# A change to a kernel

A Trainium2 kernel in raw Bass. Each change is traced through the code before it is run; then its result is given, and at the end why.

## The inputs

The reference program's inputs, by name, type and shape:

~~~text
x: float32 [128, 32, 256]
itok_B_1_198: int32 [128]
itok_Bx257_0_4111: int32 [128, 257]
itok_B_37_3939: int32 [128]
itok_B_0_7: int32 [128]
fside_8xS_0: float32 [8, 32]
L0_cond_weights: float32 [200, 32, 32]
L1_cond_Wq: float32 [256, 256]
L1_cond_Wk: float32 [128, 256]
L1_cond_Wv: float32 [128, 256]
L1_cond_Wo: float32 [256, 256]
L1_cond_q_norm_scale: float32 [32]
L1_cond_k_norm_scale: float32 [32]
L1_cond_k_blocks: float32 [4112, 4, 16, 32]
L1_cond_v_blocks: float32 [4112, 4, 16, 32]
L2_cond_weights: float32 [8, 32, 32]
L3_cond_weights: float32 [8, 32, 32]
~~~

## The kernel

This version passes the check below. Parts that the changes do not touch are left out, as marked.

~~~python
import math
from contextlib import ExitStack
import numpy as np
import concourse.bass as bass
from concourse import mybir
F32 = mybir.dt.float32
I32 = mybir.dt.int32
ALU = mybir.AluOpType
ACT = mybir.ActivationFunctionType
AX = mybir.AxisListType
P = 128
B, T, D = 128, 32, 256
H, G, HD = 8, 4, 32
GSZ = H // G
BLOCK, WINDOW = 16, 128
SUBJ = 8
EPS = 1e-6
TB = P // T
NT = B // TB
SPAN = WINDOW // BLOCK
NI = 3
SLOTS = SPAN + NI
JH = (SLOTS + 1) // 2
WS = 2 * JH
GB = 8
NG = B // GB
WP = GB * WS
WPX = (2 * GB - 1) * JH + 8
KEYS = WS * BLOCK
BE = G * BLOCK * HD
FAR = 1.0e6
MASKED = 2.0 ** 100
HEADS = H + G
QK = HEADS * HD
QKV = QK + G * HD
C_ID, C_BM, C_KAP, C_INV, C_IOTA, C_ITEM = 0, 128, 132, 132 + KEYS, 148 + KEYS, 148 + KEYS + 388
C_END = C_ITEM + NI
# ... lines 38 to 51 left out
def wait(eng, sem, value):
    if not isinstance(value, int) or value > 0:
        eng.wait_ge(sem, value)
# ... lines 55 to 58 left out
def build(nc, x, conditions, tables, kv_lens, subjects, bias, w0, w2, w2t, w3, wqkv, wo, q_scale, k_scale,
          k_cache, v_cache, consts, out):
    NBLK = tables.shape[1]
    NCACHE = k_cache.shape[0]
    ctx = ExitStack()
    with ctx:
        def sb(name, shape, dt=F32):
            return ctx.enter_context(nc.sbuf_tensor(name, shape, dt))
        def sem(name):
            return ctx.enter_context(nc.semaphore(name))
        d_w = [nc.dram_tensor(f"d_w{k}", (B, T * T), F32).ap() for k in range(2)]
        d_w23 = nc.dram_tensor("d_w23", (SUBJ, T * T), F32).ap()
        d_item = nc.dram_tensor("d_item", (B, NI), F32).ap()
        d_m1 = nc.dram_tensor("d_m1", (P, P), F32).ap()
        d_m2 = nc.dram_tensor("d_m2", (P, P), F32).ap()
        d_win = nc.dram_tensor("d_win", (2, B, WS), F32).ap()
        new_rows = nc.dram_tensor("new_rows", (B * NI * BLOCK, 2 * G * HD), F32).ap()
        patched = [nc.dram_tensor(f"patched_{k}", (B * NI, BE), F32).ap() for k in "kv"]
        xall = sb("xall", [P, NT, D])
        qt = sb("qt", [P, NT, TB, GSZ, T])
        wc = [sb(f"wc{k}", [P, NT, T]) for k in range(2)]
        xmix = [sb(f"xmix{k}", [P, T * T]) for k in range(2)]
        wsubj = sb("wsubj", [T, 4, SUBJ, T])
        wqkv_sb = sb("wqkv_sb", [P, 2, QKV])
        wo_sb = sb("wo_sb", [P, GSZ, D])
        cst = sb("cst", [P, C_END])
# ... lines 85 to 91 stand in the diff
        wini = sb("wini", [P, 2, NG], I32)
        bounds = sb("bounds", [P, B // 2, 3])
        rowi = sb("rowi", [P, 4], I32)
        blki = sb("blki", [P, 2, 2], I32)
        arena = sb("arena", [P, 4, 2, BE])
# ... lines 97 to 100 left out
        ident = cst[:, C_ID:C_ID + P]
# ... lines 102 to 104 left out
        def iota(n, first=0):
            return cst[:, C_IOTA + first:C_IOTA + first + n]
        WORK = 10240
        work = sb("work", [P, WORK])
# ... lines 109 to 137 stand in the diff
        sq = [cut(QK) for _ in range(2)]
        qn = [cut(QK) for _ in range(2)]
        qg = [cut(QK) for _ in range(2)]
        ra = [cut(QK) for _ in range(2)]
        rb = [cut(QK) for _ in range(2)]
        qkvr = [cut(QKV) for _ in range(4)]
        st = [cut(3 * HEADS) for _ in range(2)]
        at[0] = 0
# ... lines 146 to 154 left out
        x2 = [cut(D) for _ in range(2)]
        x4 = [cut(D) for _ in range(2)]
# ... lines 157 to 160 left out
        kv_i, f_i, s_i, sub_i, con_i = (smalli[:, k:k + 1] for k in range(5))
        blk_i = smalli[:, 8:8 + NI]
        kv_f, f_f, s_f, f32_f, low_f = (small[:, k:k + 1] for k in range(5))
        eps_c = small[:, 5:6]
        sidx = small[:, 8:8 + SLOTS]
        blk = small[:, 24:24 + SLOTS]
        rep = small[:, 40:40 + SLOTS]
        hit = small[:, 56:56 + SLOTS]
        base = small[:, 72:72 + NI]
        fmask = small[:, 80:96]
        cov = small[:, 96:144]
        wins = small[:, 144:192]
        keep = small[:, 192:240]
        cell = small[:, 240:288]
        ft = small[:, 288:320]
        tmp48 = small[:, 320:368]
        miss = small[:, 368:368 + SLOTS]
# ... lines 178 to 195 stand in the diff
            "qk_ready", "q_transposed", "qt_ready"))
        s_scat = [sem(f"rows_scattered{k}") for k in range(4)]
        s_stage = [sem(f"new_rows_loaded{k}") for k in range(2)]
        s_addk, s_addv, s_patched = sem("k_patched"), sem("v_patched"), sem("patched_stored")
        s_old = [sem(f"old_blocks_loaded{k}") for k in range(2)]
# ... lines 201 to 208 left out
        s_x2, s_l2, s_x4 = (sem(n) for n in ("x2_ready", "mix23_done", "x4_ready"))
# ... lines 210 to 215 left out
        psw = [ps[7][:, 256:512], ps[7][:, 0:256]]
        xv = x.rearrange("(n b) c t -> (b c) n t", b=TB)
        outv = out.rearrange("(n b) c t -> n (b c) t", b=TB)
        mixv = [d.rearrange("(n b) (c d) -> (b c) n d", b=TB, c=T) for d in d_w]
        rowsv = new_rows.rearrange("(b s o) e -> s b o e", s=NI, o=BLOCK)
        patchedv = [d.rearrange("(b s) e -> s b e", s=NI) for d in patched]
        cachev = [c.rearrange("n g o d -> n (g o d)") for c in (k_cache, v_cache)]
# ... lines 223 to 242 left out
        def window_columns(bank):
            a = bank[:, 0:4 * WPX].rearrange("p (o m) -> p o m", o=4)
            lap = a[:, :, 0:8].unsqueeze(1).broadcast_to([P, 2 * GB, 4, 8])
            return bass.AP(tensor=lap.tensor, offset=lap.offset, ap=[lap.ap[0], [JH, 2 * GB], lap.ap[2], lap.ap[3]])
# ... lines 247 to 298 stand in the diff
                    sp.wait_ge(s_addk, w - 1)
                    sp.wait_ge(s_addv, w - 1)
                sp.dma_start(stage[:, w % 2], rowsv[s][:, 8 * h:8 * h + 8, :]).then_inc(s_stage[w % 2], 16)
# ... lines 302 to 304 left out
            def b_slot(i, c):
# ... lines 306 to 312 left out
                if c % 4 == 1:
                    n, b = 4 * i + (c - 9) // 4, ((c - 9) // 4) % 2
                    if valid(n, NT):
                        wait_first(sp, s_x4, n + 1, s_passed[1])
                        sp.dma_start(outv[n], x4[b]).then_inc(s_out[b], 16)
            run_b(sp, b_slot)
            for k in range(2):
# ... lines 320 to 346 stand in the diff
                                        bmask.unsqueeze(2).broadcast_to([P, TB, T]), ALU.mult).then_inc(sm, 1)
            def a_slot(i, c):
                k = A_UN * i + c - 4
# ... lines 350 to 364 stand in the diff
                    expand(wbd[(c + 1) % 2], wc[0][:, k, :], s_wbd)
# ... lines 366 to 373 stand in the diff
                    pool.indirect_dma_start(out=new_rows,
# ... lines 375 to 384 stand in the diff
                for c in range(A_UN):
                    a_slot(i, c)
            for n in range(NT - A_UN, NT + 6):
                a_slot(n // A_UN, n % A_UN)
# ... lines 389 to 395 stand in the diff
            def b_slot(i, c):
                if c % GB == 0:
                    g, par = 2 * i + c // GB + 2, (c // GB) % 2
                    if valid(g, NG):
# ... lines 400 to 405 left out
                        for k in range(2):
                            pool.indirect_dma_start(out=arena[0:WP, par, k], out_offset=None, in_=cachev[k],
                                                    in_offset=bass.IndirectOffsetOnAxis(ap=blki[0:WP, par, 0:1], axis=0),
                                                    bounds_check=NCACHE - 1, oob_is_err=False).then_inc(s_old[par], 16)
                if c % GB == 2:
                    g, par = 2 * i + c // GB + 2, (c // GB) % 2
                    if valid(g, NG):
                        wait_first(pool, s_old[par], 32 * (i + 2), s_passed[0])
                        for k in range(2):
                            pool.indirect_dma_start(out=arena[0:WP, par, k], out_offset=None, in_=patched[k],
                                                    in_offset=bass.IndirectOffsetOnAxis(ap=blki[0:WP, par, 1:2], axis=0),
                                                    bounds_check=B * NI - 1, oob_is_err=False).then_inc(s_win[par], 16)
                if c % GB == 1:
                    g, par = 2 * i + c // GB + 1, (c // GB + 1) % 2
                    if valid(g, NG):
# ... lines 421 to 423 left out
                        nc.gpsimd.tensor_copy(qs[par], qt[:, bass.ds(2 * g, 2)].rearrange("p n b h t -> p (n b h t)")).then_inc(s_qs, 1)
                if c % 4 == 0:
                    n, par = 4 * i + c // 4 - 1, (c // 4 - 1) % 2
                    if valid(n, NT):
# ... lines 428 to 433 stand in the diff
        @block.vector
        def _(dve):
            v = nc.vector
            steps = [0]
            def link(ins):
                steps[0] += 1
                ins.then_inc(s_dve, 1)
                dve.wait_ge(s_dve, steps[0])
            dve.wait_ge(s_kv, 16)
            dve.wait_ge(s_cst, 16)
            v.tensor_scalar(f_i, kv_i, BLOCK - 1, None, ALU.bitwise_and)
            link(v.tensor_scalar(s_i, kv_i, int(math.log2(BLOCK)), None, ALU.arith_shift_right))
# ... lines 446 to 453 stand in the diff
                link(v.scalar_tensor_tensor(pick, iota(NBLK), sidx[:, j:j + 1], tab_f, ALU.is_equal, ALU.mult,
                                            accum_out=blk[:, j:j + 1]))
# ... lines 456 to 521 stand in the diff
            c2 = float(np.float32(math.floor((2 * math.pi - c1) * 2.0 ** 21) / 2.0 ** 21))
            c3 = float(np.float32(2 * math.pi - c1 - c2))
            link(v.tensor_scalar(turn, ang, 1.0 / (2 * math.pi), magic, ALU.mult, ALU.add))
            link(v.tensor_scalar(turn, turn, magic, None, ALU.subtract))
            for cc in (c1, c2, c3):
                link(v.scalar_tensor_tensor(ang, turn, -cc, ang, ALU.mult, ALU.add))
            lim = 3.1415925
            link(v.tensor_scalar(ang, ang, -lim, lim, ALU.max, ALU.min))
# ... lines 530 to 548 stand in the diff
                    wait(dve, s_xc, k - 1)
                    v.tensor_tensor(x1s[c % 2], psl[c % 2][:, 0:D], xall[:, k, :], ALU.add).then_inc(s_x1, 1)
                k = A_UN * i + c - 3
                b = (c - 3) % 2
                if valid(k, NT):
                    dve.wait_ge(s_sq, k + 1)
                    v.tensor_reduce(st[b][:, 0:HEADS], sq[b].rearrange("p (h d) -> p h d", d=HD), AX.X, ALU.add).then_inc(s_ss, 1)
                k = A_UN * i + c - 4
# ... lines 557 to 576 stand in the diff
                    dve.wait_ge(s_st, k + 1)
                    v.reciprocal(st[b][:, 2 * HEADS:3 * HEADS], st[b][:, HEADS:2 * HEADS]).then_inc(s_rc, 1)
                    dve.wait_ge(s_rc, k + 1)
                    wait(dve, s_qg, k - 1)
# ... lines 581 to 589 left out
            for n in range(NT - A_UN, NT + 6):
                a_slot(n // A_UN, n % A_UN)
# ... lines 592 to 597 stand in the diff
            def b_slot(i, c):
                U = 16 * i + c + 1
# ... lines 600 to 625 left out
                if c % 4 == 0:
                    n, b = 4 * i + c // 4 - 1, (c // 4 - 1) % 2
                    if valid(n, NT):
# ... lines 629 to 631 left out
                        for e in range(2):
                            r = slice(64 * e, 64 * e + 64)
                            v.tensor_tensor(on[b][r].rearrange("p (g d) -> p g d", g=2 * G),
                                            pso[r].rearrange("p (g e d) -> p g e d", g=2 * G, e=2)[:, :, e],
                                            rinv[b][r].unsqueeze(2).broadcast_to([64, 2 * G, HD]), ALU.mult).then_inc(s_on, 1)
                if c % 4 == 0:
                    n, b = 4 * i + (c - 8) // 4, ((c - 8) // 4) % 2
# ... lines 639 to 645 stand in the diff
                        def bound(q, k):
                            return bounds[:, bass.ds(2 * n + q, 1), k:k + 1].rearrange("p a k -> p (a k)")
                        wait(dve, s_mk, 2 * n)
                        for q in range(2):
                            v.tensor_scalar(mska[:, q], kappa, bound(q, 0), bound(q, 2), ALU.max, ALU.subtract).then_inc(s_ma, 1)
# ... lines 651 to 655 left out
                if c % 4 == 2:
                    n, b = 4 * i + (c - 6) // 4, ((c - 6) // 4) % 2
                    if valid(n, NT):
                        dve.wait_ge(s_wo, n + 1)
                        wait(dve, s_x4, n - 1)
                        wait(dve, s_l2, n - 1)
                        v.tensor_tensor(x2[b], psw[0], xall[:, bass.ds(n, 1), :].rearrange("p a d -> p (a d)"), ALU.add).then_inc(s_x2, 1)
            run_b(dve, b_slot)
# ... lines 664 to 673 stand in the diff
                    act.wait_ge(s_x1, k + 1)
                    a.copy(xall[:, k, :], x1s[c % 2]).then_inc(s_xc, 1)
# ... lines 676 to 709 left out
            def b_slot(i, c):
# ... lines 711 to 726 left out
                if valid(U, NU):
# ... lines 728 to 731 left out
                    for q in range(2):
                        e = a.activation(prob[b][:, q].rearrange("p h (o j) -> p (h o) j", j=8)[:, :, 0:JH],
                                         smx[b][:, q].rearrange("p (o j) -> p o j", j=JH), ACT.Exp,
                                         bias=nmax[b][:, q:q + 1], scale=-1.0,
                                         accum_out=rsum[((c + 1) // 4) % 2][:, G * q + g:G * q + g + 1])
                    e.then_inc(s_e, 1)
                if c % 4 == 1:
                    n, b = 4 * i + (c - 5) // 4, ((c - 5) // 4) % 2
                    if valid(n, NT):
                        act.wait_ge(s_ot, n + 1)
                        wait(act, s_wo, n - 1)
                        a.copy(ot[b], psot.rearrange("p (b h t) -> p h b t", b=TB, h=GSZ)).then_inc(s_oc, 1)
            run_b(act, b_slot)
# ... lines 745 to 750 stand in the diff
            last.then_inc(s_w23p, 1)
            pe.wait_ge(s_pairs, 1)
# ... lines 753 to 770 stand in the diff
                    mm(psl[b][:, 0:D], wbd[b], xall[:, k, :], start=True, stop=True).then_inc(s_l0, 1)
                k = A_UN * i + c - 1
# ... lines 773 to 780 left out
                if valid(k, NT):
# ... lines 782 to 784 left out
                    for d in range(2):
                        last = mm(psq[b][:, :], x1t[b][:, d], wqkv_sb[:, d, :], start=(d == 0), stop=(d == 1))
                    last.then_inc(s_qkv, 1)
# ... lines 788 to 795 stand in the diff
                    last.then_inc(s_qt, 1)
            for n in range(3 * A_UN):
# ... lines 798 to 890 left out
    wqkv = np.concatenate([a["L1_cond_Wq"].reshape(G, GSZ, HD, D).transpose(1, 0, 2, 3).reshape(H * HD, D), a["L1_cond_Wk"], a["L1_cond_Wv"]], 0).T
    wqkv = wqkv.reshape(2, P, QKV).transpose(1, 0, 2)
    wo = a["L1_cond_Wo"].T.reshape(G, GSZ, HD, D).transpose(0, 2, 1, 3).reshape(P, GSZ, D)
# ... lines 894 to 908 left out
~~~

## The check

Each version is built for the chip and then run in the instruction-level simulator with its race detector on. The run must end, and the outputs must be finite and agree with the reference within bounds. A version can fail by a data race, a semaphore race, a deadlock, NaN or inf, wrong values, a read of memory that it has not written, or a refusal by the build. The simulator fills memory that was never written with NaN and refuses most reads of bytes that still belong to an earlier tile.

## Change 1, to the kernel above

~~~diff
--- before.py
+++ after.py
@@ -85,7 +85,7 @@
         gain = sb("gain", [P, HEADS, HD])
         scales = sb("scales", [P, 2, HD])
         cos = sb("cos", [P, NT, HD // 2])
-        sin = sb("sin", [P, NT, HD // 2])
+        sin = sb("sin", [P, NT, 2, HD // 2])
         t1 = sb("t1", [P, P])
         t2 = sb("t2", [P, P])
         toki = sb("toki", [P, NT], I32)
@@ -109,29 +109,37 @@
         small = sb("small", [P, 512])
         smalli = sb("smalli", [P, 16], I32)
         at = [0]
-        def cut(n, dt=None):
+        def cut(n):
             a = work[:, at[0]:at[0] + n]
             at[0] += n
             assert at[0] <= WORK, at[0]
             return a
-        tab_f = cut(NBLK + 3)[:, 0:NBLK]
-        tab_i = cut(NBLK + 3)[:, 0:NBLK].bitcast(I32)
-        pick = cut(NBLK + 3)[:, 0:NBLK]
-        item_row = cut(B * NI)
-        same = cut(NI * B * NI).rearrange("p (s i) -> p s i", s=NI)
-        later = cut(NI * B * NI).rearrange("p (s i) -> p s i", s=NI)
-        repm = cut(B * NI)
-        m1 = cut(P)
-        m2 = cut(P)
-        pack = cut(32 + 32 + 64 + 64 + 2 * WS)
+        tabs = wc[1][:, :, :].rearrange("p n d -> p (n d)")
+        tab_f, tab_i, pick = tabs[:, 0:NBLK], tabs[:, NBLK:2 * NBLK].bitcast(I32), tabs[:, 2 * NBLK:3 * NBLK]
+        pre = arena[:, 3].rearrange("p a e -> p (a e)")
+        pat = [0]
+        def pcut(n):
+            a = pre[:, pat[0]:pat[0] + n]
+            pat[0] += n
+            assert pat[0] <= 2 * BE, pat[0]
+            return a
+        zero_row = pcut(2 * G * HD)
+        item_row = pcut(B * NI)
+        same = pcut(NI * B * NI).rearrange("p (s i) -> p s i", s=NI)
+        later_flat = pcut(NI * B * NI)
+        later = later_flat.rearrange("p (s i) -> p s i", s=NI)
+        spread = later_flat[:, 0:T * BLOCK]
+        last_num = pcut(B * NI)
+        ones = pcut(P)
+        m1 = pcut(P)
+        m2 = pcut(P)
+        pack = pcut(32 + 32 + 64 + 64 + 2 * WS)
         p_tok, p_pos = pack[:, 0:32], pack[:, 32:64]
         p_up = pack[:, 64:128].rearrange("p (h t) -> p h t", h=GSZ)
         p_low = pack[:, 128:192].rearrange("p (h t) -> p h t", h=GSZ)
         p_win = pack[:, 192:192 + 2 * WS].rearrange("p (k j) -> p k j", k=2)
-        ang = cut(NT * (HD // 2)).rearrange("p (n d) -> p n d", n=NT)
-        turn = cut(NT * (HD // 2)).rearrange("p (n d) -> p n d", n=NT)
-        biasg = cut(T)
-        at[0] = 0
+        biasg = pcut(T)
+        ang, turn = sin[:, :, 1], cos[:, :, :]
         wbd = [cut(P) for _ in range(2)]
         x1s = [cut(D) for _ in range(2)]
         x1t = [cut(D).rearrange("p (c t) -> p c t", c=2) for _ in range(2)]
@@ -178,18 +186,21 @@
         ps = [ctx.enter_context(nc.psum_tensor(f"ps{k}", [P, 512], F32)) for k in range(8)]
         s_kv, s_tab, s_cs, s_idx, s_cst = sem("kv_loaded"), sem("tables_loaded"), sem("choices_loaded"), sem("items_stored"), sem("consts_loaded")
         s_x, s_wts, s_scl = sem("x_loaded"), sem("weights_loaded"), sem("scales_loaded")
-        s_mixg, s_mixd, s_mix = sem("mixes_gathered"), sem("mixes_stored"), sem("mixes_loaded")
+        s_mixg = [sem(f"mix_gathered{k}") for k in range(2)]
+        s_mixd = [sem(f"mix_stored{k}") for k in range(2)]
+        s_mix = [sem(f"mix_loaded{k}") for k in range(2)]
+        s_biasg = sem("biases_gathered")
         s_itemrow, s_blk, s_blki = sem("item_row_loaded"), sem("blocks_found"), sem("block_indices")
         s_itemg = sem("item_blocks_gathered")
-        s_zero, s_zeroed = sem("zero_tile"), sem("new_rows_zeroed")
+        s_zero, s_zeroed, s_ones = sem("zero_row"), sem("new_rows_zeroed"), sem("ones_ready")
         s_pairs, s_cnt = sem("item_pairs"), sem("later_counts")
+        s_early, s_earlyd, s_m1 = sem("positions_ready"), sem("positions_stored"), sem("positions_loaded")
         s_pack, s_packd, s_m = sem("pack_ready"), sem("pack_stored"), sem("matrices_loaded")
         s_mz, s_mt, s_tidx = sem("matrix_cleared"), sem("matrices_transposed"), sem("indices_ready")
         s_trig, s_red = sem("angles_done"), sem("angles_reduced")
         s_dve = sem("vector_step")
         s_wsubj, s_w23p, s_w23s, s_w23d = sem("mixes_loaded_by_subject"), sem("mix_products"), sem("mixes_combined"), sem("combined_mixes_stored")
         s_gain, s_masked = sem("gain_ready"), sem("old_rows_masked")
-        s_pre = sem("prelude_done")
         s_wbd, s_l0, s_x1, s_xc, s_xt, s_xtc, s_qkv = (sem(n) for n in ("mix0_ready", "mix0_done", "x1_ready", "x1_kept", "x1_transposed", "x1t_ready", "qkv_done"))
         s_sq, s_v, s_ss, s_st, s_rc, s_qn, s_qg, s_ra, s_rb, s_qr, s_qt, s_qtc = (sem(n) for n in (
             "squares", "v_copied", "square_sums", "norms", "norm_recips", "normed", "gained", "rope_cos", "rope_sin",
@@ -247,52 +258,43 @@
         @block.sync
         def _(sp):
             sp.dma_start(kv_i, kv_lens.unsqueeze(1)).then_inc(s_kv, 16)
+            sp.dma_start(con_i, conditions.unsqueeze(1)).then_inc(s_cs, 16)
             sp.dma_start(sub_i, subjects.unsqueeze(1)).then_inc(s_cs, 16)
-            sp.dma_start(con_i, conditions.unsqueeze(1)).then_inc(s_cs, 16)
-            sp.dma_start(cst[:, :], consts).then_inc(s_cst, 16)
-            for k, w in enumerate((w2, w2t, w3)):
-                sp.dma_start(wsubj[:, k], w.rearrange("s c d -> c s d")).then_inc(s_wsubj, 16)
             sp.dma_start(tab_i, tables).then_inc(s_tab, 16)
-            sp.dma_start(scales[:, 0], q_scale.partition_broadcast(P)).then_inc(s_scl, 16)
-            sp.dma_start(scales[:, 1], k_scale.partition_broadcast(P)).then_inc(s_scl, 16)
-            sp.dma_start(xall[:, :, :], xv).then_inc(s_x, 16)
-            sp.dma_start(wqkv_sb[:, :, :], wqkv).then_inc(s_wts, 16)
-            sp.dma_start(wo_sb[:, :, :], wo).then_inc(s_wts, 16)
+            sp.wait_ge(s_early, 1)
+            sp.dma_start(d_m1[0:32, :].rearrange("n (b t) -> (n b) t", b=TB), p_pos).then_inc(s_earlyd, 16)
+            sp.dma_start(d_m1[32:96, :].rearrange("n (b t) -> (n b) t", b=2), pack[:, 64:128]).then_inc(s_earlyd, 16)
+            sp.wait_ge(s_biasg, 16)
+            sp.dma_start(d_m1[96:128, :].rearrange("n (b t) -> (n b) t", b=TB), biasg).then_inc(s_earlyd, 16)
+            sp.wait_ge(s_mixg[0], 16)
+            sp.dma_start(d_w[0], xmix[0][:, :]).then_inc(s_mixd[0], 16)
+            sp.wait_ge(s_earlyd, 48)
+            sp.dma_start(m1, d_m1).then_inc(s_m1, 16)
+            sp.wait_ge(s_mixd[0], 16)
+            sp.dma_start(wc[0][:, :, :], mixv[0]).then_inc(s_mix[0], 16)
             sp.wait_ge(s_blk, 1)
             sp.dma_start(d_item, blk[:, SPAN:SLOTS]).then_inc(s_idx, 16)
+            sp.wait_ge(s_idx, 16)
+            sp.dma_start(item_row, d_item.rearrange("b s -> (b s)").partition_broadcast(P)).then_inc(s_itemrow, 16)
+            sp.wait_ge(s_pack, 1)
+            sp.dma_start(d_m2[0:32, :].rearrange("n (b t) -> (n b) t", b=TB), p_tok).then_inc(s_packd, 16)
+            sp.dma_start(d_m2[32:96, :].rearrange("n (b t) -> (n b) t", b=2), pack[:, 128:192]).then_inc(s_packd, 16)
+            for k in range(2):
+                sp.dma_start(d_win[k], p_win[:, k]).then_inc(s_packd, 16)
+            sp.wait_ge(s_packd, 64)
+            sp.wait_ge(s_mz, 1)
+            sp.dma_start(m2[0:96, :], d_m2[0:96, :]).then_inc(s_m, 16)
+            for k in range(2):
+                sp.dma_start(m2[96 + NG * k:96 + NG * (k + 1), 0:WP],
+                             d_win[k].rearrange("(n b) j -> n (b j)", b=GB)).then_inc(s_m, 16)
             sp.wait_ge(s_w23s, 2)
             sp.dma_start(d_w23.rearrange("s (c d) -> c s d", c=T), wsubj[:, 3]).then_inc(s_w23d, 16)
-            sp.wait_ge(s_mixg, 48)
-            for k in range(2):
-                sp.dma_start(d_w[k], xmix[k][:, :]).then_inc(s_mixd, 16)
-            sp.dma_start(d_m2[96:128, :].rearrange("n (b t) -> (n b) t", b=TB), biasg).then_inc(s_mixd, 16)
-            sp.wait_ge(s_idx, 16)
-            sp.dma_start(item_row, d_item.rearrange("b s -> (b s)").partition_broadcast(P)).then_inc(s_itemrow, 16)
-            sp.wait_ge(s_mixd, 48)
-            for k in range(2):
-                sp.dma_start(wc[k][:, :, :], mixv[k]).then_inc(s_mix, 16)
-            sp.wait_ge(s_zero, 1)
-            for s in range(NI):
-                sp.dma_start(rowsv[s], arena[:, 3].rearrange("p a e -> p (a e)")
-                             .rearrange("p (o e) -> p o e", o=BLOCK)).then_inc(s_zeroed, 16)
-            sp.wait_ge(s_pack, 1)
-            sp.dma_start(d_m1[0:32, :].rearrange("n (b t) -> (n b) t", b=TB), p_tok).then_inc(s_packd, 16)
-            sp.dma_start(d_m1[32:64, :].rearrange("n (b t) -> (n b) t", b=TB), p_pos).then_inc(s_packd, 16)
-            sp.dma_start(d_m1[64:128, :].rearrange("n (b t) -> (n b) t", b=2), pack[:, 64:128]).then_inc(s_packd, 16)
-            sp.dma_start(d_m2[0:64, :].rearrange("n (b t) -> (n b) t", b=2), pack[:, 128:192]).then_inc(s_packd, 16)
-            for k in range(2):
-                sp.dma_start(d_win[k], p_win[:, k]).then_inc(s_packd, 16)
-            sp.wait_ge(s_packd, 96)
-            sp.wait_ge(s_mz, 1)
-            sp.dma_start(m1, d_m1).then_inc(s_m, 16)
-            sp.dma_start(m2[0:64, :], d_m2[0:64, :]).then_inc(s_m, 16)
-            sp.dma_start(m2[96:128, :], d_m2[96:128, :]).then_inc(s_m, 16)
-            for k in range(2):
-                sp.dma_start(m2[64 + NG * k:64 + NG * (k + 1), 0:WP],
-                             d_win[k].rearrange("(n b) j -> n (b j)", b=GB)).then_inc(s_m, 16)
+            sp.wait_ge(s_mixg[1], 16)
+            sp.dma_start(d_w[1], xmix[1][:, :]).then_inc(s_mixd[1], 16)
+            sp.wait_ge(s_mixd[1], 16)
+            sp.dma_start(wc[1][:, :, :], mixv[1]).then_inc(s_mix[1], 16)
             for k in range(4):
                 sp.wait_ge(s_scat[k], 16 * (NT // 4))
-            sp.wait_ge(s_zeroed, 48)
             for w in range(2 * NI):
                 s, h = w // 2, w % 2
                 if w >= 2:
@@ -320,27 +322,16 @@
                 sp.wait_ge(s_out[k], 16 * (NT // 2))
         @block.gpsimd
         def _(pool):
-            pool.memset(arena[:, 3], 0.0).then_inc(s_zero, 1)
-            pool.memset(m2, 0.0).then_inc(s_mz, 1)
             pool.wait_ge(s_cs, 32)
+            pool.indirect_dma_start(out=biasg, out_offset=None, in_=bias,
+                                    in_offset=bass.IndirectOffsetOnAxis(ap=sub_i, axis=0),
+                                    bounds_check=SUBJ - 1, oob_is_err=False).then_inc(s_biasg, 16)
             pool.indirect_dma_start(out=xmix[0][:, :], out_offset=None, in_=w0.rearrange("n c d -> n (c d)"),
                                     in_offset=bass.IndirectOffsetOnAxis(ap=con_i, axis=0),
-                                    bounds_check=w0.shape[0] - 1, oob_is_err=False).then_inc(s_mixg, 16)
-            pool.indirect_dma_start(out=biasg, out_offset=None, in_=bias,
-                                    in_offset=bass.IndirectOffsetOnAxis(ap=sub_i, axis=0),
-                                    bounds_check=SUBJ - 1, oob_is_err=False).then_inc(s_mixg, 16)
-            pool.wait_ge(s_w23d, 16)
-            pool.indirect_dma_start(out=xmix[1][:, :], out_offset=None, in_=d_w23,
-                                    in_offset=bass.IndirectOffsetOnAxis(ap=sub_i, axis=0),
-                                    bounds_check=SUBJ - 1, oob_is_err=False).then_inc(s_mixg, 16)
-            pool.wait_ge(s_blki, 1)
-            for s in range(NI):
-                for k in range(2):
-                    pool.indirect_dma_start(out=arena[:, s, k], out_offset=None, in_=cachev[k],
-                                            in_offset=bass.IndirectOffsetOnAxis(ap=blk_i[:, s:s + 1], axis=0),
-                                            bounds_check=NCACHE - 1, oob_is_err=False).then_inc(s_itemg, 16)
-            pool.wait_ge(s_mix, 32)
-            pool.wait_ge(s_gain, 1)
+                                    bounds_check=w0.shape[0] - 1, oob_is_err=False).then_inc(s_mixg[0], 16)
+            pool.memset(m2, 0.0).then_inc(s_mz, 1)
+            pool.memset(zero_row, 0.0).then_inc(s_zero, 1)
+            pool.memset(ones, 1.0).then_inc(s_ones, 1)
             def expand(dst, src, sm):
                 nc.gpsimd.tensor_tensor(dst.rearrange("p (b d) -> p b d", b=TB),
                                         src.unsqueeze(1).broadcast_to([P, TB, T]),
@@ -350,15 +341,9 @@
                 if valid(k, NT):
                     b = (c - 4) % 2
                     pool.wait_ge(s_qn, k + 1)
-                    wait(pool, s_rb, 2 * k - 2)
+                    wait(pool, s_rb, k - 1)
                     wait(pool, s_ra, k - 1)
                     nc.gpsimd.tensor_tensor(qg[b], qn[b], gain[:, :, :].rearrange("p h d -> p (h d)"), ALU.mult).then_inc(s_qg, 1)
-                    pool.wait_ge(s_qg, k + 1)
-                    wait(pool, s_qr, 2 * k - 2)
-                    nc.gpsimd.tensor_tensor(ra[b].rearrange("p (h d) -> p h d", d=HD // 2),
-                                            qg[b].rearrange("p (h d) -> p h d", d=HD // 2),
-                                            cos[:, k, :].unsqueeze(1).broadcast_to([P, 2 * HEADS, HD // 2]),
-                                            ALU.mult).then_inc(s_ra, 1)
                 k = A_UN * i + c + 1
                 if valid(k, NT):
                     wait(pool, s_l0, k - 1)
@@ -366,8 +351,15 @@
                 k = A_UN * i + c - 5
                 if valid(k, NT):
                     r = (c - 5) % 4
-                    pool.wait_ge(s_qr, 2 * k + 2)
+                    pool.wait_ge(s_qr, k + 1)
                     pool.wait_ge(s_v, k + 1)
+                    if isinstance(k, int) and k == 0:
+                        pool.wait_ge(s_w23d, 16)
+                        pool.indirect_dma_start(out=xmix[1][:, :], out_offset=None, in_=d_w23,
+                                                in_offset=bass.IndirectOffsetOnAxis(ap=sub_i, axis=0),
+                                                bounds_check=SUBJ - 1, oob_is_err=False).then_inc(s_mixg[1], 16)
+                        pool.wait_ge(s_zeroed, 48)
+                        pool.wait_ge(s_tidx, 1)
                     wait(pool, s_scat[r], 16 * (i + (c - 9) // 4 + 1))
                     nc.gpsimd.tensor_copy(rowi[:, r:r + 1], toki[:, bass.ds(k, 1)]).then_inc(s_ri, 1)
                     wait_first(pool, s_ri, k + 1, s_passed[0])
@@ -375,10 +367,16 @@
                                             out_offset=bass.IndirectOffsetOnAxis(ap=rowi[:, r:r + 1], axis=0),
                                             in_=qkvr[r][:, H * HD:QKV], in_offset=None,
                                             bounds_check=B * NI * BLOCK - 1, oob_is_err=False).then_inc(s_scat[r], 16)
-            pool.wait_ge(s_pre, 1)
+            pool.wait_ge(s_mix[0], 16)
+            pool.wait_ge(s_gain, 1)
             expand(wbd[0], wc[0][:, 0, :], s_wbd)
-            pool.wait_ge(s_zeroed, 48)
-            pool.wait_ge(s_trig, 2)
+            pool.wait_ge(s_blki, 1)
+            pool.wait_ge(s_itemrow, 16)
+            for s in range(NI):
+                for k in range(2):
+                    pool.indirect_dma_start(out=arena[:, s, k], out_offset=None, in_=cachev[k],
+                                            in_offset=bass.IndirectOffsetOnAxis(ap=blk_i[:, s:s + 1], axis=0),
+                                            bounds_check=NCACHE - 1, oob_is_err=False).then_inc(s_itemg, 16)
             for n in range(3 * A_UN):
                 a_slot(n // A_UN, n % A_UN)
             with pool.Fori(3, NT // A_UN - 1) as i:
@@ -389,7 +387,7 @@
             for w in range(2 * NI):
                 s, h = w // 2, w % 2
                 pool.wait_ge(s_stage[w % 2], 16 * (w // 2 + 1))
-                pool.wait_ge(s_masked, 2 * NI)
+                pool.wait_ge(s_masked, 4 * NI)
                 o = arena[:, s, 1].rearrange("p (g o d) -> p g o d", g=G, o=BLOCK)[:, :, 8 * h:8 * h + 8, :]
                 nc.gpsimd.tensor_tensor(o, o, stage[:, w % 2, :, G * HD:2 * G * HD]
                                         .rearrange("p o (g d) -> p g o d", g=G), ALU.add).then_inc(s_addv, 1)
@@ -428,6 +426,7 @@
                         wait(pool, s_l2, n - 1)
                         expand(wbd2[par], wc[1][:, bass.ds(n, 1), :].rearrange("p a d -> p (a d)"), s_w23)
             pool.wait_ge(s_qtc, NT)
+            pool.wait_ge(s_mix[1], 16)
             for b in range(2):
                 nc.gpsimd.memset(prob[b].rearrange("p g h k -> p (g h k)"), 0.0).then_inc(s_pz, 1)
             run_b(pool, b_slot)
@@ -446,8 +445,15 @@
             v.tensor_copy(kv_f, kv_i)
             v.tensor_copy(f_f, f_i)
             link(v.tensor_copy(s_f, s_i))
+            v.tensor_scalar(p_pos, iota(T), kv_f, None, ALU.add)
+            v.tensor_scalar(ft, iota(T), f_f, None, ALU.add)
+            v.tensor_scalar(low_f, s_f, float(-BLOCK), float(WINDOW - 1), ALU.mult, ALU.add)
             link(v.tensor_scalar(sidx, iota(SLOTS), s_f, float(-SPAN), ALU.add, ALU.add))
+            for h in range(GSZ):
+                v.tensor_scalar(p_up[:, h], ft, float(WINDOW), None, ALU.add)
+                v.tensor_scalar(p_low[:, h], ft, low_f, None, ALU.max)
             link(v.tensor_scalar(sidx, sidx, 0.0, float(NBLK - 1), ALU.max, ALU.min))
+            v.sem_inc(s_early, 1)
             dve.wait_ge(s_tab, 16)
             link(v.tensor_copy(tab_f, tab_i))
             for j in range(SLOTS):
@@ -456,66 +462,20 @@
             link(v.tensor_copy(blk_i, blk[:, SPAN:SLOTS]))
             v.sem_inc(s_blk, 1)
             v.sem_inc(s_blki, 1)
-            dve.wait_ge(s_w23p, 1)
-            link(v.tensor_tensor(wsubj[:, 3].rearrange("c s d -> c (s d)"), ps[6][0:T, 0:SUBJ * T],
-                                 wsubj[:, 0].rearrange("c s d -> c (s d)"), ALU.add))
-            v.sem_inc(s_w23s, 1)
-            link(v.tensor_tensor(wsubj[:, 3], wsubj[:, 3], wsubj[:, 2], ALU.add))
-            v.sem_inc(s_w23s, 1)
-            link(v.tensor_scalar(f32_f, f_f, float(T), None, ALU.add))
+            v.memset(eps_c, EPS)
+            v.tensor_scalar(f32_f, f_f, float(T), None, ALU.add)
             link(v.tensor_scalar(tmp48, iota(NI * BLOCK), f_f, None, ALU.is_ge))
-            link(v.scalar_tensor_tensor(cov, iota(NI * BLOCK), f32_f, tmp48, ALU.is_lt, ALU.mult))
-            dve.wait_ge(s_itemrow, 16)
-            for s in range(NI):
-                link(v.tensor_scalar(same[:, s], item_row, blk[:, SPAN + s:SPAN + s + 1], None, ALU.is_equal))
-                link(v.scalar_tensor_tensor(later[:, s], iota(B * NI), cst[:, C_ITEM + s:C_ITEM + s + 1], same[:, s],
-                                            ALU.is_lt, ALU.mult))
-            v.sem_inc(s_pairs, 1)
-            for j in range(SLOTS):
-                link(v.scalar_tensor_tensor(repm, item_row, blk[:, j:j + 1], iota(B * NI, 1), ALU.is_equal, ALU.mult))
-                link(v.tensor_reduce(rep[:, j:j + 1], repm, AX.X, ALU.max))
-            v.tensor_scalar(p_pos, iota(T), kv_f, None, ALU.add)
-            link(v.tensor_scalar(ft, iota(T), f_f, None, ALU.add))
-            link(v.tensor_scalar(low_f, s_f, float(-BLOCK), float(WINDOW - 1), ALU.mult, ALU.add))
-            for h in range(GSZ):
-                v.tensor_scalar(p_up[:, h], ft, float(WINDOW), None, ALU.add)
-                v.tensor_scalar(p_low[:, h], ft, low_f, None, ALU.max)
-            link(v.memset(p_win[:, 0], FAR))
-            link(v.memset(p_win[:, 1], FAR))
-            link(v.tensor_scalar(hit, rep, 0.0, None, ALU.is_gt))
-            link(v.tensor_scalar(miss, rep, 0.0, None, ALU.is_equal))
-            link(v.scalar_tensor_tensor(p_win[:, 0, 0:SLOTS], hit, FAR, blk, ALU.mult, ALU.add))
-            link(v.scalar_tensor_tensor(miss, miss, FAR, rep, ALU.mult, ALU.add))
-            link(v.tensor_scalar(p_win[:, 1, 0:SLOTS], miss, -1.0, None, ALU.add))
-            dve.wait_ge(s_cnt, 1)
-            link(v.scalar_tensor_tensor(wins, ps[0][:, 0:48], 0.0, cov, ALU.is_equal, ALU.mult))
-            link(v.tensor_scalar(keep, ps[1][:, 0:48], 0.0, None, ALU.is_equal))
-            link(v.tensor_scalar(base, rep[:, SPAN:SLOTS], float(BLOCK), -float(BLOCK) - FAR, ALU.mult, ALU.add))
-            for s in range(NI):
-                v.scalar_tensor_tensor(cell[:, 16 * s:16 * s + 16], iota(BLOCK), base[:, s:s + 1],
-                                       wins[:, 16 * s:16 * s + 16], ALU.add, ALU.mult)
-            link(v.tensor_scalar(fmask, iota(BLOCK), f_f, None, ALU.is_equal))
-            link(v.tensor_scalar(cell, cell, FAR, None, ALU.add))
-            link(v.tensor_scalar(p_tok, cell[:, 0:T], fmask[:, 0:1], None, ALU.mult))
-            for f in range(1, BLOCK):
-                link(v.scalar_tensor_tensor(p_tok, cell[:, f:f + T], fmask[:, f:f + 1], p_tok, ALU.mult, ALU.add))
-            v.sem_inc(s_pack, 1)
+            v.scalar_tensor_tensor(cov, iota(NI * BLOCK), f32_f, tmp48, ALU.is_lt, ALU.mult)
+            v.tensor_scalar(fmask, iota(BLOCK), f_f, None, ALU.is_equal)
             dve.wait_ge(s_scl, 32)
-            link(v.tensor_scalar(gain[:, 0:H, :], scales[:, 0].unsqueeze(1).broadcast_to([P, H, HD]),
-                                 1.0, 256.0 ** -0.5, ALU.add, ALU.mult))
+            v.tensor_scalar(gain[:, 0:H, :], scales[:, 0].unsqueeze(1).broadcast_to([P, H, HD]),
+                            1.0, 256.0 ** -0.5, ALU.add, ALU.mult)
             link(v.tensor_scalar(gain[:, H:HEADS, :], scales[:, 1].unsqueeze(1).broadcast_to([P, G, HD]),
                                  1.0, None, ALU.add))
             v.sem_inc(s_gain, 1)
             dve.wait_ge(s_mt, 1)
-            v.tensor_copy(t1[:, :], ps[2][:, 0:P])
-            link(v.tensor_copy(t2[:, :], ps[3][:, 0:P]))
-            v.tensor_copy(toki[:, :], t1[:, 0:NT])
-            v.tensor_scalar(bounds[:, :, 0], t1[:, 64:128], MASKED, None, ALU.mult)
-            link(v.tensor_scalar(bounds[:, :, 1], t2[:, 0:64], 1.0, MASKED, ALU.add, ALU.mult))
-            v.tensor_tensor(bounds[:, :, 2], bounds[:, :, 0], bounds[:, :, 1], ALU.subtract)
-            link(v.tensor_copy(wini[:, :, :].rearrange("p k n -> p (k n)"), t2[:, 64:64 + 2 * NG]))
-            v.sem_inc(s_tidx, 1)
-            link(v.tensor_tensor(ang, t1[:, NT:2 * NT].unsqueeze(2).broadcast_to([P, NT, HD // 2]),
+            link(v.tensor_copy(t1[:, :], ps[3][:, 0:P]))
+            link(v.tensor_tensor(ang, t1[:, 0:NT].unsqueeze(2).broadcast_to([P, NT, HD // 2]),
                                  inv.unsqueeze(1).broadcast_to([P, NT, HD // 2]), ALU.mult))
             magic = 1.5 * 2.0 ** 23
             c1 = 6.28125
@@ -530,19 +490,68 @@
             link(v.scalar_tensor_tensor(turn, ang, -1.0, ang, ALU.mult, ALU.max))
             link(v.tensor_scalar(turn, turn, -1.0, math.pi / 2, ALU.mult, ALU.add))
             v.sem_inc(s_red, 1)
-            link(v.memset(eps_c, EPS))
-            dve.wait_ge(s_itemg, 32 * NI)
+            dve.wait_ge(s_itemrow, 16)
             for s in range(NI):
-                for k in range(2):
-                    o = arena[:, s, k].rearrange("p (g o d) -> p g o d", g=G, o=BLOCK)
-                    m = keep[:, 16 * s:16 * s + 16].unsqueeze(1).broadcast_to([P, G, BLOCK])
-                    v.tensor_tensor(o, o, m.unsqueeze(3).broadcast_to([P, G, BLOCK, HD]), ALU.mult).then_inc(s_masked, 1)
-            dve.wait_ge(s_trig, 2)
-            dve.wait_ge(s_masked, 2 * NI)
-            v.sem_inc(s_pre, 1)
-            dve.wait_ge(s_x, 16)
+                ins = v.tensor_scalar(same[:, s], item_row, blk[:, SPAN + s:SPAN + s + 1], None, ALU.is_equal)
+            link(ins)
+            for s in range(NI):
+                ins = v.scalar_tensor_tensor(later[:, s], iota(B * NI), cst[:, C_ITEM + s:C_ITEM + s + 1], same[:, s],
+                                             ALU.is_lt, ALU.mult)
+            link(ins)
+            v.sem_inc(s_pairs, 1)
+            dve.wait_ge(s_w23p, 1)
+            link(v.tensor_tensor(wsubj[:, 3].rearrange("c s d -> c (s d)"), ps[6][0:T, 0:SUBJ * T],
+                                 wsubj[:, 0].rearrange("c s d -> c (s d)"), ALU.add))
+            v.sem_inc(s_w23s, 1)
+            link(v.tensor_tensor(wsubj[:, 3], wsubj[:, 3], wsubj[:, 2], ALU.add))
+            v.sem_inc(s_w23s, 1)
+            dve.wait_ge(s_cnt, 1)
+            v.scalar_tensor_tensor(wins, ps[0][:, 0:48], 0.0, cov, ALU.is_equal, ALU.mult)
+            v.tensor_scalar(keep, ps[1][:, 0:48], 0.0, None, ALU.is_equal)
+            link(v.scalar_tensor_tensor(last_num, ps[2][:, 0:B * NI], 0.0, iota(B * NI, 1), ALU.is_equal, ALU.mult))
+            for j in range(SLOTS):
+                link(v.scalar_tensor_tensor(later_flat[:, 0:B * NI], item_row, blk[:, j:j + 1], last_num,
+                                            ALU.is_equal, ALU.mult, accum_out=rep[:, j:j + 1]))
+            v.memset(p_win.rearrange("p k j -> p (k j)"), FAR)
+            v.tensor_scalar(hit, rep, 0.0, None, ALU.is_gt)
+            v.tensor_scalar(base, rep[:, SPAN:SLOTS], float(BLOCK), -float(BLOCK) - FAR, ALU.mult, ALU.add)
+            link(v.tensor_scalar(miss, rep, 0.0, None, ALU.is_equal))
+            v.scalar_tensor_tensor(p_win[:, 0, 0:SLOTS], hit, FAR, blk, ALU.mult, ALU.add)
+            for s in range(NI):
+                v.scalar_tensor_tensor(cell[:, 16 * s:16 * s + 16], iota(BLOCK), base[:, s:s + 1],
+                                       wins[:, 16 * s:16 * s + 16], ALU.add, ALU.mult)
+            link(v.scalar_tensor_tensor(miss, miss, FAR, rep, ALU.mult, ALU.add))
+            v.tensor_scalar(p_win[:, 1, 0:SLOTS], miss, -1.0, None, ALU.add)
+            lap = cell[:, 0:T].unsqueeze(2).broadcast_to([P, T, BLOCK])
+            lap = bass.AP(tensor=lap.tensor, offset=lap.offset, ap=[lap.ap[0], lap.ap[1], [1, BLOCK]])
+            link(v.tensor_tensor(spread.rearrange("p (t f) -> p t f", f=BLOCK), lap,
+                                 fmask.unsqueeze(1).broadcast_to([P, T, BLOCK]), ALU.mult))
+            link(v.tensor_reduce(p_tok, spread.rearrange("p (t f) -> p t f", f=BLOCK), AX.X, ALU.add))
+            link(v.tensor_scalar(p_tok, p_tok, FAR, None, ALU.add))
+            v.sem_inc(s_pack, 1)
+            def late_indices():
+                dve.wait_ge(s_mt, 2)
+                link(v.tensor_copy(t2[:, :], ps[7][:, 0:P]))
+                v.tensor_copy(toki[:, :], t2[:, 0:NT])
+                v.tensor_scalar(bounds[:, :, 0], t1[:, 32:96], MASKED, None, ALU.mult)
+                v.tensor_copy(wini[:, :, :].rearrange("p k n -> p (k n)"), t2[:, 96:96 + 2 * NG])
+                link(v.tensor_scalar(bounds[:, :, 1], t2[:, 32:96], 1.0, MASKED, ALU.add, ALU.mult))
+                link(v.tensor_tensor(bounds[:, :, 2], bounds[:, :, 0], bounds[:, :, 1], ALU.subtract))
+                v.sem_inc(s_tidx, 1)
+            def mask_items(m):
+                s, k, h = m // 4, (m // 2) % 2, m % 2
+                if m == 0:
+                    dve.wait_ge(s_itemg, 32 * NI)
+                o = arena[:, s, k].rearrange("p (g o d) -> p g o d", g=G, o=BLOCK)[:, 2 * h:2 * h + 2]
+                mask = keep[:, 16 * s:16 * s + 16].unsqueeze(1).broadcast_to([P, 2, BLOCK])
+                v.tensor_tensor(o, o, mask.unsqueeze(3).broadcast_to([P, 2, BLOCK, HD]), ALU.mult).then_inc(s_masked, 1)
             def a_slot(i, c):
                 k = A_UN * i + c
+                if isinstance(k, int) and k == 3:
+                    late_indices()
+                if isinstance(k, int) and NT - 4 <= k < NT + 2:
+                    mask_items(2 * (k - NT + 4))
+                    mask_items(2 * (k - NT + 4) + 1)
                 if valid(k, NT):
                     dve.wait_ge(s_l0, k + 1)
                     wait(dve, s_xt, k - 1)
@@ -557,20 +566,22 @@
                 b, r = (c - 4) % 2, (c - 4) % 4
                 if valid(k, NT):
                     q4 = qg[b].rearrange("p (h e d) -> p h e d", e=2, d=HD // 2)
+                    sw = bass.AP(tensor=q4.tensor, offset=q4[:, :, 1].offset, ap=[q4.ap[0], q4.ap[1], [-(HD // 2), 2], q4.ap[3]])
                     b4 = rb[b].rearrange("p (h e d) -> p h e d", e=2, d=HD // 2)
-                    a4 = ra[b].rearrange("p (h e d) -> p h e d", e=2, d=HD // 2)
-                    o4 = qkvr[r][:, 0:QK].rearrange("p (h e d) -> p h e d", e=2, d=HD // 2)
-                    sn = sin[:, k, :].unsqueeze(1).broadcast_to([P, HEADS, HD // 2])
+                    sn = sin[:, k].unsqueeze(1).broadcast_to([P, HEADS, 2, HD // 2])
+                    cs = cos[:, k, :].unsqueeze(1).broadcast_to([P, 2 * HEADS, HD // 2])
                     dve.wait_ge(s_qg, k + 1)
-                    wait(dve, s_qr, 2 * k - 2)
-                    for e in range(2):
-                        v.tensor_tensor(b4[:, :, e], q4[:, :, 1 - e], sn, ALU.mult).then_inc(s_rb, 1)
-                    dve.wait_ge(s_rb, 2 * k + 2)
+                    if isinstance(k, int) and k == 0:
+                        dve.wait_ge(s_trig, 3)
+                    wait(dve, s_qr, k - 1)
+                    v.tensor_tensor(b4, sw, sn, ALU.mult).then_inc(s_rb, 1)
+                    v.tensor_tensor(ra[b].rearrange("p (h d) -> p h d", d=HD // 2), qg[b].rearrange("p (h d) -> p h d", d=HD // 2),
+                                    cs, ALU.mult).then_inc(s_ra, 1)
+                    dve.wait_ge(s_rb, k + 1)
                     dve.wait_ge(s_ra, k + 1)
                     wait(dve, s_scat[r], 16 * (i + (c - 8) // 4 + 1))
                     wait(dve, s_qt, k - 3)
-                    v.tensor_tensor(o4[:, :, 0], a4[:, :, 0], b4[:, :, 0], ALU.subtract).then_inc(s_qr, 1)
-                    v.tensor_tensor(o4[:, :, 1], a4[:, :, 1], b4[:, :, 1], ALU.add).then_inc(s_qr, 1)
+                    v.tensor_tensor(qkvr[r][:, 0:QK], ra[b], rb[b], ALU.add).then_inc(s_qr, 1)
                 k = A_UN * i + c - 3
                 b = (c - 3) % 2
                 if valid(k, NT):
@@ -592,6 +603,7 @@
             for w in range(2 * NI):
                 s, h = w // 2, w % 2
                 dve.wait_ge(s_stage[w % 2], 16 * (w // 2 + 1))
+                dve.wait_ge(s_masked, 4 * NI)
                 o = arena[:, s, 0].rearrange("p (g o d) -> p g o d", g=G, o=BLOCK)[:, :, 8 * h:8 * h + 8, :]
                 v.tensor_tensor(o, o, stage[:, w % 2, :, 0:G * HD].rearrange("p o (g d) -> p g o d", g=G),
                                 ALU.add).then_inc(s_addk, 1)
@@ -639,7 +651,7 @@
                     if valid(n, NT):
                         dve.wait_ge(s_l2, n + 1)
                         wait(dve, s_out[b], 16 * (2 * i + ((c - 8) // 4 - 2) // 2 + 1))
-                        v.scalar_tensor_tensor(x4[b], psw[1], t2[:, bass.ds(96 + n, 1)], x2[b], ALU.add, ALU.add).then_inc(s_x4, 1)
+                        v.scalar_tensor_tensor(x4[b], psw[1], t1[:, bass.ds(96 + n, 1)], x2[b], ALU.add, ALU.add).then_inc(s_x4, 1)
                 if c % 4 == 1:
                     n, par = 4 * i + c // 4 + 1, (c // 4 + 1) % 2
                     if valid(n, NT):
@@ -664,10 +676,24 @@
         @block.scalar
         def _(act):
             a = nc.scalar
+            act.dma_start(cst[:, :], consts).then_inc(s_cst, 16)
+            act.dma_start(scales[:, 0], q_scale.partition_broadcast(P)).then_inc(s_scl, 16)
+            act.dma_start(scales[:, 1], k_scale.partition_broadcast(P)).then_inc(s_scl, 16)
+            for k, w in enumerate((w2, w2t, w3)):
+                act.dma_start(wsubj[:, k], w.rearrange("s c d -> c s d")).then_inc(s_wsubj, 16)
+            act.dma_start(xall[:, 0:NT // 4, :], xv[:, 0:NT // 4, :]).then_inc(s_x, 16)
+            act.dma_start(wqkv_sb[:, :, :], wqkv).then_inc(s_wts, 16)
+            act.dma_start(wo_sb[:, :, :], wo).then_inc(s_wts, 16)
             act.wait_ge(s_red, 1)
-            a.activation(sin[:, :, :], ang, ACT.Sin).then_inc(s_trig, 1)
+            a.activation(sin[:, :, 0], ang, ACT.Sin, scale=-1.0).then_inc(s_trig, 1)
+            act.wait_ge(s_trig, 1)
+            a.activation(sin[:, :, 1], ang, ACT.Sin).then_inc(s_trig, 1)
             a.activation(cos[:, :, :], turn, ACT.Sin).then_inc(s_trig, 1)
-            act.wait_ge(s_pre, 1)
+            act.wait_ge(s_itemrow, 16)
+            act.dma_start(xall[:, NT // 4:NT, :], xv[:, NT // 4:NT, :]).then_inc(s_x, 16)
+            act.wait_ge(s_zero, 1)
+            for s in range(NI):
+                act.dma_start(rowsv[s], zero_row.unsqueeze(1).broadcast_to([P, BLOCK, 2 * G * HD])).then_inc(s_zeroed, 16)
             def a_slot(i, c):
                 k = A_UN * i + c
                 if valid(k, NT):
@@ -745,6 +771,9 @@
         @block.tensor
         def _(pe):
             mm = nc.tensor.matmul
+            pe.wait_ge(s_cst, 16)
+            pe.wait_ge(s_m1, 16)
+            nc.tensor.transpose(ps[3][:, 0:P], m1, ident).then_inc(s_mt, 1)
             pe.wait_ge(s_wsubj, 48)
             for s in range(SUBJ):
                 last = mm(ps[6][0:T, T * s:T * (s + 1)], wsubj[:, 1, s], wsubj[:, 2, s], start=True, stop=True)
@@ -753,18 +782,20 @@
             for m, bank in ((later, ps[0]), (same, ps[1])):
                 for s in range(NI):
                     for r in range(NI):
-                        last = mm(bank[:, 16 * s:16 * s + 16], m[:, r].rearrange("p (b s) -> p s b", s=NI)[:, s],
-                                  cov[:, 16 * r:16 * r + 16], start=(r == 0), stop=(r == NI - 1))
+                        mm(bank[:, 16 * s:16 * s + 16], m[:, r].rearrange("p (b s) -> p s b", s=NI)[:, s],
+                           cov[:, 16 * r:16 * r + 16], start=(r == 0), stop=(r == NI - 1))
+            pe.wait_ge(s_ones, 1)
+            for r in range(NI):
+                last = mm(ps[2][:, 0:B * NI], ones, later[:, r], start=(r == 0), stop=(r == NI - 1))
             last.then_inc(s_cnt, 1)
-            pe.wait_ge(s_m, 80)
-            nc.tensor.transpose(ps[2][:, 0:P], m1, ident)
-            nc.tensor.transpose(ps[3][:, 0:P], m2, ident).then_inc(s_mt, 1)
             pe.wait_ge(s_wts, 32)
-            pe.wait_ge(s_x, 16)
-            pe.wait_ge(s_tidx, 1)
+            pe.wait_ge(s_x, 32)
             def a_slot(i, c):
                 k = A_UN * i + c
                 b = c % 2
+                if isinstance(k, int) and k == 2:
+                    pe.wait_ge(s_m, 48)
+                    nc.tensor.transpose(ps[7][:, 0:P], m2, ident).then_inc(s_mt, 1)
                 if valid(k, NT):
                     pe.wait_ge(s_wbd, k + 1)
                     wait(pe, s_x1, k - 1)
@@ -788,8 +819,10 @@
                 k = A_UN * i + c - 5
                 b, r = (c - 5) % 2, (c - 5) % 4
                 if valid(k, NT):
-                    pe.wait_ge(s_qr, 2 * k + 2)
+                    pe.wait_ge(s_qr, k + 1)
                     wait(pe, s_qtc, k - 1)
+                    if isinstance(k, int) and k == 1:
+                        pe.wait_ge(s_tidx, 1)
                     q = qkvr[r][:, 0:H * HD].rearrange("p (h e) -> p h e", h=GSZ)
                     for h in range(GSZ):
                         last = nc.tensor.transpose(psqt[b][:, P * h:P * (h + 1)], q[:, h], ident)
~~~

### Trace

1. The hunks, in order.
- `sin` gains a halves dimension: [P, 32, 2, 16].
- `cut` temporaries move: tables into `wc[1]`, most others into `arena[:, 3]`, and `ang`/`turn` into `sin`/`cos`. `at[0] = 0` goes from that place.
- Semaphores are split (`s_mixg`, `s_mixd`, `s_mix`) or added (`s_biasg`, `s_early`, `s_earlyd`, `s_m1`, `s_ones`). `s_pre` goes.
- SP: new load/store order, with matrix m1 early and m2 later.
- Pool: `ra` leaves; the `xmix[1]` gather moves to token block 0; item gathers follow the first expand.
- DVE: reordered prelude, `last_num`, `spread`, `late_indices`, 12 `mask_items`, fused rope.
- ACT: loads, three trig activations, zero stores.
- PE: m1 into `ps[3]`, counts in `ps[0..2]`, m2 into `ps[7]` in slot 2.

2. Space in `arena[:, 3]`. BE = 2048, so 4096 columns. The cuts are 256 + 384 + 1152 + 1152 + 384 + 128 + 128 + 128 + 216 + 32 = 3960. WS = 12 gives pack = 216. The assertion holds. `spread` takes 512 of `later_flat`'s 1152. `sin` grows by 2048 bytes per partition; the full SBUF total cannot be formed.

3. Does anything land in `arena[:, 3]` or `wc[1]` too soon? The reload `wc[1]` follows `s_mixg[1]`, and SP has waited for `s_blk`, after the last use of `tab_f` and `pick`. The printed item gathers write `arena[:, s]` with s = 0, 1, 2. Window gathers use par 0 and 1. Row staging follows all `s_scat`. Closed for the printed accesses.

4. Removed `s_zeroed` wait on SP. Pool waits `s_zeroed` ≥ 48 at k = 0, before the first scatter; SP waits on all four scatter semaphores, so the zero stores precede its reads. The Trainium skill's DMA page makes the full count, not queue order, the completion signal; three DMAs give exactly 48.

5. Matrix 1. `p_pos` and `p_up` precede the linked `sidx` step and `s_early`. Three stores give `s_earlyd` 48. Rows 0:32, 32:96 and 96:128 become `t1` columns for positions, upper bounds and bias. Readers use `t1[:, 0:NT]`, `t1[:, 32:96]` and `t1[:, 96 + n]`. All agree.

6. Matrix 2. Stores: 16 + 16 + 32 = 64, matching `s_packd`. Loads: 16 + 32 = 48, matching `s_m`. Rows 0:32 are tokens, 32:96 lower bounds, 96:112 and 112:128 windows. NG = 16, so `t2[:, 96:128]` fills `wini`. The unused columns of the last rows come from the memset, ordered by `s_mz`.

7. Counts. PE sums `later` over partitions with `ones`; zero means that no later item has the same block. `last_num` keeps i + 1 there. At most one matching item remains, so the accumulated sum equals the old maximum. `later_flat` is overwritten only after `s_cnt`, carried by the last matmul. Each pass over j is linked.

8. `lap` reads cell[t + f], at most 31 + 15 = 46, inside 48. `fmask` keeps one f. Values near -1.0e6 are integers, exact in fp32, and FAR is added afterwards. `p_tok` keeps its old value. The column blocks of `cell` precede the linked `miss` step, so `lap` reads finished data.

9. Trig. `ang` lives in `sin[:, :, 1]`. ACT writes `sin[:, :, 0]` = -sin, waits `s_trig` ≥ 1, then overwrites the second half in place, and then cos in place. DVE waits 3 before block 0. `sw` starts at half 1 and steps -16: e = 0 reads q1, e = 1 reads q0. The sum gives q0·cos - q1·sin and q1·cos + q0·sin. The signs are right, and three free dimensions are used.

10. Rope counts. For k = 0 the waits are `s_qg` 1, `s_rb` 1, `s_ra` 1, `s_qr` 1 on PE and Pool. For k = 20, overwriting `qg` needs `s_rb` and `s_ra` 19, hence blocks 0 to 18 read. `rb` and `ra` need `s_qr` 19. For k = 31 the same arithmetic gives 30. Two-buffer reuse is covered.

11. Can the engines block? DVE slot 3 needs `s_mt` 2; PE slot 2 needs `s_m` 48; SP issues these loads after `s_pack`, before waiting on `s_mixg[1]`. Pool's block 0 step waits `s_w23d`, `s_zeroed` and `s_tidx`. SP stores w23 after `s_w23s` 2, which DVE gives before `s_cnt`. ACT issues zero stores before its slots. DVE's early `s_mt` 1 needs `s_cst` and `s_m1`, which SP reaches without `s_blk`. No cycle is found.

12. `mask_items`. The tail runs n from NT - A_UN. With k from 28 to 33, m covers 0 to 11: twelve increments, equal to 4·NI. A_UN is left out; the printed `% 4` indices fit 4, which puts k = 28 in the static tail. Both add loops wait for 12.

13. `xall`. PE waits `s_x` 32, covering both loads. DVE's direct wait is gone, but it reads `xall` after `s_l0`, which follows PE's wait. Closed.

14. PSUM. Does `ps[7]` collide with phase A? PE waits `s_tidx` before the block 1 transpose into `psqt[1]`, consistent with that tile lying in `ps[7]`: DVE has copied the bank by then. `ps[6]` is read by DVE before any `s_qr`, so `psqt[0]` would also be safe there.

15. Could the first two mix matmuls overwrite `ps[0]` or `ps[1]` before DVE reads `wins` and `keep`? After `s_cnt`, PE waits `s_wts`, `s_x` and `s_wbd`. None of these follows DVE's reads: `s_gain` precedes them, and the second x load needs `s_red`, `s_trig` and `s_itemrow`, none of which waits for them. So `psl[0]` or `psl[1]` in banks 0, 1 or 2 would be a race, with `s_pairs` too early to help. The `psl` assignment is in the left-out lines 210 to 215. The prelude now touches banks 0, 1, 2, 3, 6 and 7 and leaves 4 and 5 free, which would suit `psl` there. From slot 2 on, `s_m` 48 follows `s_pack` and thereby the reads. This point stays unresolved.

16. Weighing. Arithmetic, layout, counts, the scatter chain and the wait graph all close on the printed lines. The riskiest new access with a printed close is the m2 transpose into `ps[7]`, closed by `pe.wait_ge(s_tidx, 1)` at k = 1. The one open danger is a PSUM data race of the first `psl` writes against `ps[0]`/`ps[1]`, which depends on an unseen bank map. No fault follows from the printed lines, so the forecast is a pass, with a data race as the main alternative.

Verdict before the run: it passes the check (chance of passing: 62 in 100).

### Result

The version was refused by the build.

~~~text
AssertionError: ran out of SBUF while allocating tensor small (dt.float32[128, 512]); need 2048B, have 1184B (base=228160, top=229344)
  line 939, in kernel: build(nc, *args, out)
  line 109, in build: small = sb("small", [P, 512])
  line 66, in sb: return ctx.enter_context(nc.sbuf_tensor(name, shape, dt))
~~~

## Trying a fix

Step 2 left the SBUF total open. The message says that `small` needs 2048 B per partition and 1184 B remain between base 228160 and top 229344, so 864 B are missing. `smalli` follows with 64 B, so 928 B must be found. The line that set it off is `sin = sb("sin", [P, NT, 2, HD // 2])`, which adds 32 * 16 * 4 = 2048 B. The fused rope needs both halves, so space has to come from elsewhere. The change makes `t2` temporary: only `late_indices` reads it, since the bias is now in `t1`. Its 512 B fit in `arena[:, 3]`, where 3960 + 128 = 4088 of 4096 columns are used. The printed cuts of `small` end at 368 + 11 = 379, so 384 columns suffice and save another 512 B. Shrinking `WORK` would rest on left-out cuts.

~~~diff
--- before.py
+++ after.py
@@ -88,5 +88,4 @@
         sin = sb("sin", [P, NT, 2, HD // 2])
         t1 = sb("t1", [P, P])
-        t2 = sb("t2", [P, P])
         toki = sb("toki", [P, NT], I32)
         wini = sb("wini", [P, 2, NG], I32)
@@ -107,5 +106,5 @@
         WORK = 10240
         work = sb("work", [P, WORK])
-        small = sb("small", [P, 512])
+        small = sb("small", [P, 384])
         smalli = sb("smalli", [P, 16], I32)
         at = [0]
@@ -140,4 +139,5 @@
         p_win = pack[:, 192:192 + 2 * WS].rearrange("p (k j) -> p k j", k=2)
         biasg = pcut(T)
+        t2 = pcut(P)
         ang, turn = sin[:, :, 1], cos[:, :, :]
         wbd = [cut(P) for _ in range(2)]
~~~

The two savings give 1024 B against 928 B, leaving 96 B after `smalli`. `t2` is read before `s_tidx`; the scatters wait for it, and staging waits for the scatters, so likely reuse of `arena[:, 3]` comes later. A left-out allocation of more than 96 B after `smalli`, or a left-out use of `small` past column 384, would break the build. The hidden second fault could be step 15's PSUM race on the first `psl` writes. A pass is somewhat more likely than not. Chance of passing: 64 in 100.

The patched version failed with a data race.

~~~text
PsumBankConflict: PSUM bank conflict (core 0): DVE READ(ps0) and the earlier PE WRITE(ps0) both use PSUM bank 0, partitions 0-31, and nothing orders them: the earlier instruction is PE instruction #31 and engine DVE is only synchronized with PE instructions through #30. Two engines may not access one 2048-byte PSUM bank within the same 32-partition quadrant at the same time, reads included and whether or not their bytes overlap (here partitions 0-127 on PE and 0-127 on DVE): the bank is one single-ported RAM per partition and the hardware does not arbitrate. On trn2 the NEFF runs to completion and NRT reports TRAINIUM_NC_ERROR_TYPE_PSUM_COLLISION (NRT_EXEC_COMPLETED_WITH_ERR, code 1004), a colliding read can return corrupted data and a colliding Activation or DVE write is mostly dropped; measured for every pairing of a PE write, an Activation read or write and a DVE read or write in one block, clean across quadrants and across banks. Order the two with a semaphore wait, or put them on different banks. (neuron-cc's scheduler fences such pairs, in a pass concourse does not run; Tile se
~~~

### A second try, on top of the first

The first fault is gone: the allocations pass, and the PSUM race that step 15 left open shows. The message names a DVE read of `ps0` against PE write #31, with DVE synchronized only through #30. PE issues 1 transpose of `m1`, 8 products, 18 pair counts and 3 `ones` matmuls: 30, the last carrying `s_cnt`. So #31 is likely the first `psl[0]` matmul in bank 0, against the read for `wins`. The change set it off by dropping `pe.wait_ge(s_tidx, 1)` before the slots: matrix 1, `s_gain` and the x loads no longer follow the count reads. A repair can make PE wait until `wins`, `keep` and `last_num` have read banks 0, 1 and 2. A semaphore after the linked third read does so, while waiting for `s_pack` or `s_tidx` would hold PE longer.

~~~diff
--- before.py
+++ after.py
@@ -194,5 +194,5 @@
         s_itemg = sem("item_blocks_gathered")
         s_zero, s_zeroed, s_ones = sem("zero_row"), sem("new_rows_zeroed"), sem("ones_ready")
-        s_pairs, s_cnt = sem("item_pairs"), sem("later_counts")
+        s_pairs, s_cnt, s_cntread = sem("item_pairs"), sem("later_counts"), sem("later_counts_read")
         s_early, s_earlyd, s_m1 = sem("positions_ready"), sem("positions_stored"), sem("positions_loaded")
         s_pack, s_packd, s_m = sem("pack_ready"), sem("pack_stored"), sem("matrices_loaded")
@@ -510,4 +510,5 @@
             v.tensor_scalar(keep, ps[1][:, 0:48], 0.0, None, ALU.is_equal)
             link(v.scalar_tensor_tensor(last_num, ps[2][:, 0:B * NI], 0.0, iota(B * NI, 1), ALU.is_equal, ALU.mult))
+            v.sem_inc(s_cntread, 1)
             for j in range(SLOTS):
                 link(v.scalar_tensor_tensor(later_flat[:, 0:B * NI], item_row, blk[:, j:j + 1], last_num,
@@ -791,4 +792,5 @@
             pe.wait_ge(s_wts, 32)
             pe.wait_ge(s_x, 32)
+            pe.wait_ge(s_cntread, 1)
             def a_slot(i, c):
                 k = A_UN * i + c
~~~

PE now starts its slots only after DVE has read all three count banks; the earlier reads of `ps[3]` and `ps[6]` precede the same increment. DVE needs `s_mt` 1, `s_w23p` and `s_cnt` from PE there, all given before the new wait, so no cycle arises. One semaphore and one increment match the wait for 1. The remaining risk is a later fault that this one hid, such as the slot 2 transpose into `ps[7]` or a left-out reader. A pass is more likely. Chance of passing: 74 in 100.

The patched version passed the check.

The run confirms that the build fits and that the `psl` writes no longer race with the count reads; the patched version was not run on a chip. The patch cures both faults, and PE's first two mix matmuls still need not wait for `s_pack`. Two readings fail: "the x loads no longer follow the count reads", although `xall` was loaded without waiting for them before, and "`s_tidx` would hold PE longer", although waiting there deadlocks with `late_indices`. The tries rested on left-out lines for the `psl` banks, for other readers of `t2`, for later uses of `arena[:, 3]` and for uses of `small` past column 384; of the `psl` banks the message shows only bank 0.

## Why change 1 failed

The first rule comes from the build's message: all SBUF tensors allocated at the same time must together fit below the allocator's top. Before the change, `small` would have ended at 228160 and `smalli` at 228224, leaving 1120 bytes, so the larger `sin` did not fit. Moving the prelude temporaries gave nothing back, because `WORK = 10240` and `arena` keep their sizes and the new cuts are only views.

The second rule is in the Trainium skill's PSUM page: two engines may not access one bank and quadrant at the same time, and the hardware does not arbitrate. PE's old waits before its slots, for `s_m` at 80 and for `s_tidx`, each protected the count reads, because both were reached only after them. The change moved the wait for matrix 2 to slot 2 and the wait for `s_tidx` to block 1, both behind the first `psl` writes. The increment of `s_cntread` after the linked third read, with PE's wait before its slots, restores the order.

On a chip. The build refuses this version, so no program exists and nothing reaches a chip.

The trace in hindsight. Step 2 stopped too soon at "the full SBUF total cannot be formed". The exact total does need left-out lines, but a lower bound would have been enough. The step noted the 2048-byte growth but did not add up the `sb` shapes, so step 16's "No fault follows from the printed lines" had no SBUF total behind it.

The printed `sb` shapes before `small`, with the new `sin` and including `work`, sum to 211596 bytes. `small` and `smalli` bring it to 213708, above the about 208 KiB that the SBUF page leaves after the DMA scratch.

Step 15 held: it named the missing order between the DVE count reads and the first `psl` writes, and the first try's run showed that race in bank 0. Step 16 kept it open but still forecast a pass, although nothing printed ordered the pair. Step 15's remark that banks 4 and 5 would suit `psl` was no evidence that `psl` lay there.

To carry over. When a change enlarges a tensor in a kernel whose printed allocations already come near the SBUF limit, add up every `sb` shape in bytes. Moving temporaries that are already cuts from one existing tensor to another frees no space while both tensors keep their sizes. When a change removes or moves a wait at a phase boundary, list every PSUM access, read or write, that the wait had ordered against another engine's access to the same bank and quadrant in the next phase, and find what orders each pair now.
